# A change to a kernel

A Trainium2 kernel in raw Bass. Each change is traced through the code before it is run; then its result is given, and at the end why.

## The inputs

From the reference program:

~~~python
kernel_name = 'mk_early_fusion_d1_tok_img1024_r4_c33859'
~~~

The reference program's inputs, by name, type and shape:

~~~text
x: float32 [8, 64, 256, 4]
txt: float32 [8, 128, 256]
L0_tok_Wq_w: float32 [64, 64]
L0_tok_Wq_b: float32 [64]
L0_tok_Wk_w: float32 [64, 64]
L0_tok_Wk_b: float32 [64]
L0_tok_Wv_w: float32 [64, 64]
L0_tok_Wv_b: float32 [64]
L0_tok_w_bias: float32 [256, 256]
L0_tok_out_w: float32 [256, 256]
L0_tok_out_b: float32 [256]
L0_tok_ln_g: float32 [256]
L0_tok_ln_b: float32 [256]
L0_tok_local_mask: bool [256, 256]
L0_attn_W_in: float32 [256, 1024]
L0_attn_conv_w: float32 [512, 4]
L0_attn_conv_b: float32 [512]
L0_attn_W_x: float32 [512, 48]
L0_attn_W_dt: float32 [16, 512]
L0_attn_b_dt: float32 [512]
L0_attn_A_log: float32 [512, 16]
L0_attn_D: float32 [512]
L0_attn_W_out: float32 [512, 256]
L0_attn_gamma: float32 [256]
L0_attn_beta: float32 [256]
L0_ffn_norm_w: float32 [256]
L0_ffn_w_macro: float32 [4, 256]
L0_ffn_w_micro: float32 [4, 2, 256]
L0_ffn_w1: float32 [8, 512, 256]
L0_ffn_w2: float32 [8, 256, 512]
~~~

## The kernel

This version passes the check below. Parts that the changes do not touch are left out, as marked.

~~~python
from contextlib import ExitStack
import concourse.bass as bass
from concourse import mybir
F32 = mybir.dt.float32
BF16 = mybir.dt.bfloat16
F16 = mybir.dt.float16
I32 = mybir.dt.int32
ACT = mybir.ActivationFunctionType
ALU = mybir.AluOpType
AX = mybir.AxisListType.X
P = 128
B, F, L, H = 8, 64, 256, 4
LT = 128
D = H * F
T = L + LT
TB = T // P
LB = L // P
KB = D // P
DIN = 2 * D
M = DIN // P
S = 16
R = D // 16
TAPS = 4
G, EPG = 4, 2
E = G * EPG
FF = 512
FB = FF // P
LOOPS = 2
NX = LOOPS * E
LOG = G + E
W_TOP = 2.0 ** 14
LN_EPS, RMS_EPS, TOP_EPS = 1e-5, 1e-6, 1e-9
ROWS = ("out_b", "ln_g", "ln_b", "gamma", "beta")
C_CONV, C_CONVB, C_BDT, C_D, C_A = 0, TAPS, TAPS + 1, TAPS + 2, TAPS + 3
CH = TAPS + 3 + S
BESIDE = [[("project", 0)], [("mix", 0)], [("mix_out", 0)], [("widen", 0)], [("states_in", 0)],
          [("delta", 0)], *[[("scan", 2 * j), ("scan", 2 * j + 1)] for j in range(S // 2)],
          [("mamba_out", 0)], [("route", 0)]]
def schedule(mamba, experts):
    beside = BESIDE if mamba else [[]] * NX
    steps = [("load", 0)] if mamba else []
    if not experts:
        flat = [step for group in beside for step in group]
        steps += [("w1_max", e) for e in range(E // 2)] + flat[:2] + [("w1_max", e) for e in range(E // 2, E)]
        steps += flat[2:4] + [("w1_scale", 0)] + flat[4:7]
        for e in range(E):
            steps += flat[7 + e:8 + e] + [("w1_split", e)]
        return steps + flat[7 + E:] + [("handover", 0)]
    for n in range(NX):
        steps += [("expert", n)] + beside[n]
        if n % E == E - 1:
            steps.append(("last_expert", n))
        if n == E - 1:
            steps.append(("route", 1))
    return steps + [("store", 0)] + ([("handover", 0)] if mamba else [])
def fusion_kernel(nc, x, txt, w_qkv, w_bias_t, mask_t, out_w, rows, w_in, chan, w_x, w_dt, w_out,
                  w_route, norm_w, w1, w2, ident, pick, lower, out):
    with ExitStack() as ctx:
        def sb(name, shape, dt=F32):
            return ctx.enter_context(nc.sbuf_tensor(name, shape, dt))
        def pb(name, shape):
            return ctx.enter_context(nc.psum_tensor(name, shape, F32))
        sems = {}
        def sem(name):
            sems[name] = ctx.enter_context(nc.semaphore(name))
            return sems[name]
        W1 = sb("W1", [P, 2, E, KB, FF], F16)
        W2 = sb("W2", [P, E, FB, D])
        WIN = sb("WIN", [P, KB, 2 * DIN])
        WX = sb("WX", [P, M, P])
        WDT = sb("WDT", [R, DIN])
        WOUT = sb("WOUT", [P, M, D])
        OW = sb("OW", [P, KB, D])
        WQ = sb("WQ", [F + 1, 4 * F])
        EWT = sb("EWT", [P, LB, L])
        ROW = sb("ROW", [P, len(ROWS), D])
        CHAN = sb("CHAN", [P, M, CH])
        WRF = sb("WRF", [P, KB, LOG])
        WR = sb("WR", [P, 2, KB, LOG], F16)
        NW = sb("NW", [P, KB])
        WMAX = sb("WMAX", [P, E + 1, KB])
        TOPW = sb("TOPW", [P, 4])
        WSCALE = sb("WSCALE", [P, KB])
        UNSCALE = sb("UNSCALE", [P, 1])
        IDENT = sb("IDENT", [P, P])
        PICKF = sb("PICKF", [P, 2 * S])
        PICK = sb("PICK", [P, 2 * S], BF16)
        LOWER = sb("LOWER", [P, TB, G * G])
        HALF = sb("HALF", [P, TB])
        X = sb("X", [F + 1, H, L])
        YTT = sb("YTT", [P, KB, L])
# ... lines 92 to 94 left out
        STAT = sb("STAT", [P, TB, 6])
        MV = sb("MV", [P, TB, 2])
        VE = sb("VE", [P, TB])
        RSTD = sb("RSTD", [P, TB])
        U = sb("U", [P, M, T])
        SZ = sb("SZ", [P, M, T])
        DT = sb("DT", [R, T])
        BC3 = sb("BC3", [P, T], BF16)
        HI = sb("HI", [P, T], BF16)
        REST = sb("REST", [P, T])
        DEL = sb("DEL", [P, M, T])
        DU = sb("DU", [P, M, T])
        Y = sb("Y", [P, M, T])
        DA = sb("DA", [P, 2, M, T])
        DB = sb("DB", [P, M, T])
        HS = sb("HS", [P, M, T])
        HC = sb("HC", [P, 2, M, T])
        XB, EX, CONV = DB, HS, HS
        OPE, LNO = HC[:, 0], HC[:, 1]
        scratch = HC[:, :, :, :].rearrange("p a m t -> p (a m t)")
        EK = scratch[:, 0:1024].rearrange("p (b n) -> p b n", b=LB)
        SG = scratch[:, 1024:1536].rearrange("p (b n) -> p b n", b=LB)
        RES = scratch[:, 1536:2048].rearrange("p (b n) -> p b n", b=LB)
        YT = scratch[:, 2048:2560].rearrange("p (b n) -> p b n", b=LB)
        DD = scratch[:, 2560:3072].rearrange("p (b n) -> p b n", b=LB)
        MASK = scratch[:, 0:LB * L].bitcast(I32).rearrange("p (b n) -> p b n", b=LB)
        H2 = sb("H2", [P, TB, D])
        Z = sb("Z", [P, TB, D])
        ZN = sb("ZN", [P, TB, D])
        OUT = scratch[:, 0:TB * D].rearrange("p (b n) -> p b n", b=TB)
        ZNT = sb("ZNT", [P, LOOPS, 2, KB, T], F16)
        HH = sb("HH", [P, 2, FB, T])
        STAGE = HH[:, :, :, :].rearrange("p a f t -> p (a f t)").rearrange("p (s k n) -> p s k n", s=3, k=KB)
        SS = sb("SS", [P, TB])
        SSE = sb("SSE", [P, TB])
        RMS = sb("RMS", [P, TB])
        LG = sb("LG", [P, TB, LOG])
        PR = sb("PR", [P, TB, LOG])
        MX = sb("MX", [P, TB, 1 + G])
        SM = sb("SM", [P, TB, 1 + G])
        RK = sb("RK", [P, 2, TB, G * G])
        RANK = sb("RANK", [P, TB, G])
        TOP = sb("TOP", [P, 6, TB, G])
        TS = sb("TS", [P, 2, TB])
        COMB = sb("COMB", [P, LOOPS, TB, E])
        HP = pb("HP", [P, 2, 512])
        YP = pb("YP", [P, 2, 512])
        MP = pb("MP", [P, 4, 512])
        def y_out(tb):
            return YP[:, tb // 2, (tb % 2) * D:(tb % 2 + 1) * D]
        ZTP = (MP[:, 2:4], HP)
        LGP = (MP[:, 1, D:D + TB * LOG], YP[:, 1, D:D + TB * LOG])
        weights_in = ctx.enter_context(nc.semaphore("weights_in"))
        w2_in = ctx.enter_context(nc.semaphore("w2_in"))
        mask_in = ctx.enter_context(nc.semaphore("mask_in"))
        v_prep = ctx.enter_context(nc.semaphore("v_prep"))
        prepared = ctx.enter_context(nc.semaphore("prepared"))
        prep_chain = ctx.enter_context(nc.semaphore("prep_chain"))
        arrived = ctx.enter_context(nc.semaphore("arrived"))
        go = ctx.enter_context(nc.semaphore("go"))
        sp_seen = ctx.enter_context(nc.semaphore("sp_seen"))
# ... lines 156 to 205 left out
        zn_turned = [sem(f"zn_turned{j}") for j in range(LOOPS)]
        znt_high = [sem(f"znt_high{j}") for j in range(LOOPS)]
        znt_low = [sem(f"znt_low{j}") for j in range(LOOPS)]
        logits_done = [sem(f"logits_done{j}") for j in range(LOOPS)]
        lg_shifted = [sem(f"lg_shifted{j}") for j in range(LOOPS)]
        lg_exped = [sem(f"lg_exped{j}") for j in range(LOOPS)]
        z_made = sem("z_made")
        w1_in = [sem(f"w1_in{j}") for j in range(3)]
        w1_maxed = sem("w1_maxed")
        top_in, top_out = sem("top_in"), sem("top_out")
        w1_scaled = sem("w1_scaled")
        w1_high, w1_timed, w1_low = sem("w1_high"), sem("w1_timed"), sem("w1_low")
        hidden = sem("hidden")
        silued = sem("silued")
        y_done = sem("y_done")
        y_added = sem("y_added")
        out_made = sem("out_made")
        stored = sem("stored")
        first, last = min(s.num for s in sems.values()), max(s.num for s in sems.values())
        assert last - first + 1 == len(sems)
        def run(eng, emit, meet):
            emit(eng, 0, True, False)
            meet(eng, 0)
            with eng.Fori(1, B) as i:
                emit(eng, i, True, True)
                meet(eng, i)
            emit(eng, B, False, True)
        def meet(eng, i):
            eng.drain().then_inc(arrived, 1)
            eng.wait_ge(go, i + 1)
        block = ctx.enter_context(nc.Block())
        @block.sync
        def _(sp):
# ... lines 239 to 244 left out
            for dst, src in loads:
                sp.dma_start(dst, src).then_inc(weights_in, 16)
            def emit(eng, i, mamba, experts):
                for stage, _k in schedule(mamba, experts):
                    if stage == "load":
# ... lines 250 to 273 left out
            def meet_sp(eng, i):
                turn = i + 1 if isinstance(i, int) else eng.snap(i + 1)
                eng.sem_inc(arrived, 1)
                eng.wait_ge(go, turn)
                eng.sem_inc(sp_seen, 1)
            run(sp, emit, meet_sp)
        @block.tensor
        def _(pe):
            pe.wait_ge(prepared, 3)
            def emit(pe, i, mamba, experts):
                def mix_matmul(out_, lhsT, rhs, k, n):
                    return nc.tensor.matmul(out_, lhsT, rhs, start=(k == 0), stop=(k == n - 1))
                def second_layer(n):
                    e = n % E
                    pe.wait_ge(silued, FB * (n + 1))
                    for tb in range(TB):
                        if tb % 2 == 0 and n:
                            pe.wait_ge(y_added, TB * (n - 1) + min(tb + 2, TB))
                        if tb == 2 and n == E:
                            pe.wait_ge(lg_shifted[1], 2)
                        for fb in range(FB):
                            mm = mix_matmul(y_out(tb), HH[:, n % 2, fb, tb * P:(tb + 1) * P], W2[:, e, fb, :], fb, FB)
                        if tb % 2 or tb == TB - 1:
                            mm.then_inc(y_done, 1)
                for stage, k in schedule(mamba, experts):
                    if stage == "project":
# ... lines 300 to 307 left out
                        pe.wait_ge(res_made, LB)
                        pe.wait_ge(q_exped, LB)
                        for tb in range(LB):
                            for s in range(LB):
                                mm = mix_matmul(MP[:, tb, :], EWT[:, s, tb * P:(tb + 1) * P], EK[:, s, :], s, LB)
                            mm.then_inc(mixed, 1)
                    elif stage == "mix_out":
                        pe.wait_ge(yt_made, 1)
                        for kb in range(KB):
                            for tb in range(LB):
                                mm = nc.tensor.transpose(MP[:, 2, kb * L + tb * P:kb * L + (tb + 1) * P],
                                                         YT[:, tb, kb * P:(kb + 1) * P], IDENT[:, :])
                        mm.then_inc(yt_turned, 1)
                        pe.wait_ge(ytt_copied, 1)
                        for tb in range(LB):
                            for kb in range(KB):
                                mm = mix_matmul(MP[:, 3, tb * D:(tb + 1) * D], YTT[:, kb, tb * P:(tb + 1) * P],
                                                OW[:, kb, :], kb, KB)
                        mm.then_inc(out_projected, 1)
                    elif stage == "widen":
                        pe.wait_ge(x2_made, 1)
                        for kb in range(KB):
                            for tb in range(TB):
                                mm = nc.tensor.transpose(MP[:, kb, tb * P:(tb + 1) * P],
                                                         X2[:, tb, kb * P:(kb + 1) * P], IDENT[:, :])
                        mm.then_inc(x2_turned, 1)
                        pe.wait_ge(x2t_copied, 1)
                        for m in range(2 * M):
                            if m >= M:
                                pe.wait_ge(conv_done, m - M + 1)
                            for kb in range(KB):
                                mm = mix_matmul(MP[:, (m + 2) % 4, 0:T], WIN[:, kb, m * P:(m + 1) * P],
                                                X2T[:, kb, :], kb, KB)
                            mm.then_inc(widened, 1)
# ... lines 342 to 384 left out
                            for kb in range(KB):
                                for j, (a, b) in enumerate(((0, 0), (0, 1), (1, 0))):
                                    mm = mix_matmul(LGP[k][:, tb * LOG:(tb + 1) * LOG],
                                                    ZNT[:, k, a, kb, tb * P:(tb + 1) * P],
                                                    WR[:, b, kb, :], 3 * kb + j, 3 * KB)
                        mm.then_inc(logits_done[k], 1)
                    elif stage == "expert":
                        loop = k // E
                        if k == 0:
                            pe.wait_ge(w2_in, 16)
                        for fb in range(FB):
                            n = FB * k + fb
                            if n % (FB * E) >= 2:
                                pe.wait_ge(silued, n - 1)
                            for kb in range(KB):
                                for j, (a, b) in enumerate(((0, 0), (0, 1), (1, 0))):
                                    mm = mix_matmul(HP[:, fb % 2, 0:T], W1[:, a, k % E, kb, fb * P:(fb + 1) * P],
                                                    ZNT[:, loop, b, kb, :], 3 * kb + j, 3 * KB)
                            mm.then_inc(hidden, 1)
                        if k % E:
                            second_layer(k - 1)
                    elif stage == "last_expert":
                        second_layer(k)
            run(pe, emit, meet)
        @block.scalar
        def _(act):
            act.wait_ge(weights_in, 16 * 14)
            act.wait_ge(prep_chain, 1)
            nc.scalar.activation(EWT[:, :, :], EWT[:, :, :], ACT.Exp).then_inc(prepared, 1)
            nc.scalar.activation(CHAN[:, :, C_A:], CHAN[:, :, C_A:], ACT.Exp).then_inc(prep_chain, 1)
            act.wait_ge(prep_chain, 2)
            nc.scalar.mul(CHAN[:, :, C_A:], CHAN[:, :, C_A:], -1.0).then_inc(prepared, 1)
            act.wait_ge(prepared, 3)
            def emit(act, i, mamba, experts):
                for stage, k in schedule(mamba, experts):
                    if stage == "project":
                        for lb in range(LB):
                            act.wait_ge(proj_done, lb + 1)
                            pj = MP[:, 2 * lb:2 * lb + 2, :].rearrange("p b (h n) -> p (b h) n", n=D)
                            nc.scalar.activation(EK[:, lb, D:].rearrange("p (h n) -> p h n", h=H), pj[:, :, F:2 * F],
                                                 ACT.Exp).then_inc(k_exped, 1)
                            nc.scalar.activation(SG[:, lb, :].rearrange("p (h n) -> p h n", h=H), pj[:, :, 0:F],
                                                 ACT.Exp, scale=-1.0).then_inc(q_exped, 1)
                    elif stage == "mix_out":
                        act.wait_ge(yt_turned, 1)
                        nc.scalar.activation(YTT[:, :, :].rearrange("p k t -> p (k t)"), MP[:, 2, :],
                                             ACT.Copy).then_inc(ytt_copied, 1)
                    elif stage == "widen":
                        act.wait_ge(x2_turned, 1)
                        nc.scalar.activation(X2T[:, :, :], MP[:, 0:KB, 0:T], ACT.Copy).then_inc(x2t_copied, 1)
                        for m in range(M):
                            act.wait_ge(conv_done, m + 1)
                            nc.scalar.activation(U[:, m, :], CONV[:, m, :], ACT.Silu).then_inc(u_made, 1)
                        for m in range(M):
                            act.wait_ge(widened, M + m + 1)
                            nc.scalar.activation(SZ[:, m, :], MP[:, (m + 2) % 4, 0:T], ACT.Silu).then_inc(sz_made, 1)
                    elif stage == "states_in":
                        act.wait_ge(dbc_done, 1)
                        nc.scalar.activation(DT[:, :], MP[0:R, 2, 0:T], ACT.Copy).then_inc(dt_copied, 1)
                    elif stage == "delta":
                        act.wait_ge(u_made, M)
                        for m in range(M):
                            act.wait_ge(delta_done, m + 1)
                            nc.scalar.activation(XB[:, m, :], MP[:, (m + 3) % 4, 0:T], ACT.Identity,
                                                 bias=CHAN[:, m, C_BDT:C_BDT + 1]).then_inc(xb_made, 1)
                        act.wait_ge(xb_made, M)
                        nc.scalar.activation(EX[:, :, :], XB[:, :, :], ACT.Abs).then_inc(s_chain, 1)
                        act.wait_ge(s_chain, 1)
                        nc.scalar.activation(EX[:, :, :], EX[:, :, :], ACT.Exp, scale=-1.0).then_inc(ex_made, 1)
                        act.wait_ge(ope_made, 1)
                        nc.scalar.activation(LNO, OPE, ACT.Ln).then_inc(ln_made, 1)
                    elif stage == "scan":
                        if k == 0:
                            act.wait_ge(del_made, 1)
                        if k >= 2:
                            act.wait_ge(scanned, k - 1)
                        for m in range(M):
                            ins = nc.scalar.activation(DA[:, k % 2, m, 1:], DEL[:, m, 1:], ACT.Exp,
                                                       scale=CHAN[:, m, C_A + k:C_A + k + 1])
                        ins.then_inc(da_made, 1)
                    elif stage == "route":
                        if not k:
                            act.wait_ge(z_made, 1)
                        for tb in range(TB):
                            if k:
                                act.wait_ge(y_added, TB * (E - 1) + tb + 1)
                            nc.scalar.activation(ZN[:, tb, :], (Z if k else X2)[:, tb, :], ACT.Square,
                                                 accum_out=SS[:, tb:tb + 1]).then_inc(squares[k], 1)
                        act.wait_ge(zn_turned[k], 1)
                        nc.scalar.activation(ZNT[:, k, 0], ZTP[k][:, :, 0:T], ACT.Copy).then_inc(znt_high[k], 1)
                        act.wait_ge(lg_shifted[k], 2)
                        nc.scalar.activation(PR[:, :, :], LG[:, :, :], ACT.Exp).then_inc(lg_exped[k], 1)
                    elif stage == "expert":
                        if k >= 2:
                            act.wait_ge(y_done, 2 * (k - 1))
                        for fb in range(FB):
                            act.wait_ge(hidden, FB * k + fb + 1)
                            nc.scalar.activation(HH[:, k % 2, fb, :], HP[:, fb % 2, 0:T], ACT.Silu,
                                                 scale=UNSCALE[:, 0:1]).then_inc(silued, 1)
                    elif stage == "w1_split":
                        act.wait_ge(w1_scaled, 1)
                        act.wait_ge(w1_in[(E + k) % 3], 16 * ((E + k) // 3 + 1))
                        for kb in range(KB):
                            nc.scalar.activation(W1[:, 0, k, kb, :], STAGE[:, (E + k) % 3, kb, :], ACT.Copy,
                                                 scale=WSCALE[:, kb:kb + 1]).then_inc(w1_high, 1)
                    elif stage == "handover":
                        act.wait_ge(z_made, 1)
                        if experts:
                            act.wait_ge(out_made, 1)
                        nc.scalar.activation(H2[:, :, :], H1[:, :, :], ACT.Copy).then_inc(h2_copied, 1)
            run(act, emit, meet)
        @block.vector
        def _(dve):
# ... lines 498 to 509 left out
            def emit(dve, i, mamba, experts):
                count = [0]
                def link(ins):
                    count[0] += 1
                    ins.then_inc(v_chain, 1)
                    dve.wait_ge(v_chain, count[0])
                def variance(src, var):
                    for tb in range(TB if src is not None else 0):
                        ins = v.bn_stats(STAT[:, tb, :], src[:, tb, :])
                        if tb < TB - 1:
                            ins.then_inc(v_chain, 1)
                            count[0] += 1
                    link(ins)
                    for tb in range(TB):
                        ins = v.bn_aggr(MV[:, tb, :], STAT[:, tb, :])
                        if tb < TB - 1:
                            ins.then_inc(v_chain, 1)
                            count[0] += 1
                    link(ins)
                    v.tensor_scalar(VE[:, :], MV[:, :, 1], LN_EPS, None, ALU.add).then_inc(var, 1)
                def normalise(dst, src, blocks, rstd):
                    dve.wait_ge(rstd, 1)
                    for tb in range(blocks):
                        ins = v.tensor_scalar(dst[:, tb, :], src[:, tb, :], MV[:, tb, 0:1], RSTD[:, tb:tb + 1],
                                              ALU.subtract, ALU.mult)
                        if tb < blocks - 1:
                            ins.then_inc(v_chain, 1)
                            count[0] += 1
                    return ins
                def add_expert(n):
                    for tb in range(TB):
                        dve.wait_ge(y_done, 2 * n + tb // 2 + 1)
                        if n:
                            dve.wait_ge(y_added, TB * (n - 1) + tb + 1)
                        v.scalar_tensor_tensor(out=Z[:, tb, :], in0=y_out(tb), scalar=COMB[:, n // E, tb, n % E:n % E + 1],
                                               in1=Z[:, tb, :], op0=ALU.mult, op1=ALU.add).then_inc(y_added, 1)
                def wide(ap):
                    return ap.rearrange("p m t -> p (m t)")
                for stage, k in schedule(mamba, experts):
                    if stage == "project":
                        for lb in range(LB):
# ... lines 551 to 556 left out
                            v.tensor_tensor(RES[:, lb, :].rearrange("p (h n) -> p h n", h=H),
                                            ROW[:, 0, :].rearrange("p (h n) -> p h n", h=H),
                                            pj[:, :, 3 * F:4 * F], ALU.add).then_inc(res_made, 1)
                    elif stage == "mix":
                        dve.wait_ge(q_exped, LB)
# ... lines 562 to 571 left out
                        dve.wait_ge(x_in, 32)
                        variance(H1, var1)
                        normalise(X2, H1, LB, rstd1).then_inc(h1_scaled, 1)
                        dve.wait_ge(h1_made, 1)
                        variance(H1, var2)
                        normalise(X2, H1, TB, rstd2).then_inc(x2_made, 1)
                    elif stage == "widen":
                        for m in range(M):
                            dve.wait_ge(widened, m + 1)
                            xin = MP[:, (m + 2) % 4, 0:T]
                            link(v.tensor_scalar(CONV[:, m, :], xin, CHAN[:, m, TAPS - 1:TAPS],
                                                 CHAN[:, m, C_CONVB:C_CONVB + 1], ALU.mult, ALU.add))
                            for j in range(1, TAPS):
# ... lines 585 to 591 left out
                    elif stage == "states_in":
                        dve.wait_ge(dt_copied, 1)
                        for q in (1, 2, 3):
# ... lines 595 to 604 left out
                            link(v.tensor_copy(HI[a:b, :], REST[a:b, :]))
                            v.tensor_tensor(BC3[a:b, :], REST[a:b, :], HI[a:b, :], ALU.subtract).then_inc(bc_split, 1)
                    elif stage == "delta":
                        dve.wait_ge(ex_made, 1)
# ... lines 609 to 656 left out
                    elif stage == "w1_max":
                        dve.wait_ge(w1_in[k % 3], 16 * (k // 3 + 1))
                        v.tensor_reduce(WMAX[:, k, :], STAGE[:, k % 3], AX, ALU.max, apply_absolute_value=True).then_inc(w1_maxed, 1)
                    elif stage == "w1_scale":
                        link(v.tensor_reduce(WMAX[:, E, :], WRF[:, :, :], AX, ALU.max, apply_absolute_value=True))
# ... lines 662 to 664 left out
                        v.tensor_reduce(TOPW[:, 0:1], WMAX[:, :, :].rearrange("p e k -> p (e k)"), AX,
                                        ALU.max, apply_absolute_value=True).then_inc(top_in, 1)
                        dve.wait_ge(top_out, 1)
                        link(v.tensor_scalar(TOPW[:, 1:2], TOPW[:, 1:2], 1e-30, None, ALU.max))
# ... lines 669 to 678 left out
                    elif stage == "route":
                        dve.wait_ge(squares[k], TB)
                        v.tensor_scalar(SSE[:, :], SS[:, :], 1.0 / D, RMS_EPS, ALU.mult, ALU.add).then_inc(ms_made[k], 1)
                        dve.wait_ge(rms_made[k], 1)
                        for tb in range(TB):
                            v.tensor_scalar(ZN[:, tb, :], (Z if k else X2)[:, tb, :], RMS[:, tb:tb + 1], None,
                                            ALU.mult).then_inc(zn_made[k], 1)
                        dve.wait_ge(znt_high[k], 1)
                        v.tensor_tensor(ZNT[:, k, 1], ZTP[k][:, :, 0:T], ZNT[:, k, 0], ALU.subtract)\
                            .then_inc(znt_low[k], 1)
                        dve.wait_ge(logits_done[k], 1)
                        lgp = LGP[k].rearrange("p (b n) -> p b n", b=TB)
                        link(v.tensor_scalar(LG[:, :, :], lgp, UNSCALE[:, 0:1], None, ALU.mult))
                        link(v.tensor_reduce(MX[:, :, 0], LG[:, :, 0:G], AX, ALU.max))
                        link(v.tensor_reduce(MX[:, :, 1:],
                                             LG[:, :, G:].rearrange("p b (g e) -> p b g e", e=EPG), AX, ALU.max))
                        v.tensor_tensor(LG[:, :, 0:G], LG[:, :, 0:G], MX[:, :, 0:1].to_broadcast([P, TB, G]),
                                        ALU.subtract).then_inc(lg_shifted[k], 1)
                        v.tensor_tensor(LG[:, :, G:].rearrange("p b (g e) -> p b g e", e=EPG),
                                        LG[:, :, G:].rearrange("p b (g e) -> p b g e", e=EPG),
                                        MX[:, :, 1:].unsqueeze(3).to_broadcast([P, TB, G, EPG]),
                                        ALU.subtract).then_inc(lg_shifted[k], 1)
                        dve.wait_ge(lg_exped[k], 1)
                        macro = PR[:, :, 0:G]
# ... lines 703 to 727 left out
                        link(v.reciprocal(share, share))
                        link(v.tensor_tensor(lead, lead, share, ALU.mult))
                        link(v.tensor_tensor(weight, lead, kept, ALU.mult))
                        link(v.tensor_tensor(second, micro[:, :, :, 1], micro[:, :, :, 0], ALU.is_gt))
                        comb = COMB[:, k].rearrange("p b (g e) -> p b g e", e=EPG)
                        link(v.tensor_tensor(comb[:, :, :, 1], second, weight, ALU.mult))
                        link(v.tensor_tensor(comb[:, :, :, 0], weight, comb[:, :, :, 1], ALU.subtract))
                    elif stage == "expert":
                        if k % E:
                            add_expert(k - 1)
                    elif stage == "last_expert":
                        add_expert(k)
                    elif stage == "store":
                        dve.wait_ge(y_added, TB * NX)
                        v.tensor_tensor(OUT[:, :, :], H2[:, :, :], Z[:, :, :], ALU.add).then_inc(out_made, 1)
                    elif stage == "handover":
                        if experts:
# ... lines 745 to 748 left out
        def _(pool):
            pool.wait_ge(prepared, 3)
            def emit(pool, i, mamba, experts):
                g = nc.gpsimd
                def power(dst, src, var, rstd, n):
                    pool.wait_ge(var, n)
                    g.tensor_tensor(dst, src, HALF[:, :], ALU.pow).then_inc(rstd, 1)
                for stage, k in schedule(mamba, experts):
                    if stage == "mix_out":
                        power(RSTD[:, :], VE[:, :], var1, rstd1, 1)
                        pool.wait_ge(h1_scaled, 1)
                        g.tensor_tensor(H1[:, 0:LB, :], X2[:, 0:LB, :], ROW[:, 1:2, :].to_broadcast([P, LB, D]),
                                        ALU.mult).then_inc(g_chain, 1)
                        pool.wait_ge(g_chain, 1)
                        g.tensor_tensor(H1[:, 0:LB, :], H1[:, 0:LB, :], ROW[:, 2:3, :].to_broadcast([P, LB, D]),
                                        ALU.add).then_inc(h1_made, 1)
                        power(RSTD[:, :], VE[:, :], var2, rstd2, 1)
                    elif stage == "states_in":
                        pool.wait_ge(u_made, M)
                        for m in range(M):
                            g.tensor_scalar(Y[:, m, :], U[:, m, :], CHAN[:, m, C_D:C_D + 1], None, ALU.mult)\
                                .then_inc(y_started, 1)
                        pool.wait_ge(y_started, M)
                    elif stage == "scan":
                        pool.wait_ge(hc_made, k + 1)
                        if k:
                            pool.wait_ge(y_summed, k)
                        g.tensor_tensor(Y[:, :, :], Y[:, :, :], HC[:, k % 2], ALU.add).then_inc(y_summed, 1)
                    elif stage == "mamba_out":
                        power(RSTD[:, :], VE[:, :], var3, rstd3, 1)
                        power(RSTD[:, :], VE[:, :], var4, rstd4, 1)
                    elif stage == "route":
                        power(RMS[:, :], SSE[:, :], ms_made[k], rms_made[k], 1)
                    elif stage == "w1_scale":
                        pool.wait_ge(top_in, 1)
                        g.partition_all_reduce(TOPW[:, 1:2], TOPW[:, 0:1], P, bass.bass_isa.ReduceOp.max)\
                            .then_inc(top_out, 1)
                    elif stage == "w1_split":
                        pool.wait_ge(w1_high, KB * (k + 1))
                        slot = STAGE[:, (E + k) % 3]
                        for kb in range(KB):
                            g.tensor_scalar(slot[:, kb, :], slot[:, kb, :], WSCALE[:, kb:kb + 1], None,
                                            ALU.mult).then_inc(w1_timed, 1)
                        pool.wait_ge(w1_timed, KB * (k + 1))
                        g.tensor_tensor(W1[:, 1, k], slot, W1[:, 0, k], ALU.subtract).then_inc(w1_low, 1)
            def meet_pool(pool, i):
                pool.wait_ge(arrived, 4)
                pool.drain()
                pool.sem_clear(range(first, last + 1))
                pool.sem_clear(arrived)
                pool.sem_inc(go, 1)
            run(pool, emit, meet_pool)
def _blocks(a, p=P):
    import numpy as np
    return np.ascontiguousarray(np.moveaxis(a.reshape(-1, p, *a.shape[1:]), 0, 1))
def kernel(**inputs):
# ... lines 805 to 853 left out
    args = [nc.dram_tensor(f"in_{k}", v.shape, mybir.dt.from_np(v.dtype), kind="ExternalInput").ap()
            for k, v in arrays.items()]
    args.append(nc.dram_tensor("out_h", (B, T, D), F32, kind="ExternalOutput").ap())
# ... lines 857 to 860 left out
~~~

## The check

Each version is built for the chip and then run in the instruction-level simulator with its race detector on. The run must end, and the outputs must be finite and agree with the reference within bounds. A version can fail by a data race, a semaphore race, a deadlock, NaN or inf, wrong values, a read of memory that it has not written, or a refusal by the build. The simulator fills memory that was never written with NaN and refuses most reads of bytes that still belong to an earlier tile.

## Change 1, to the kernel above

~~~diff
--- before.py
+++ after.py
@@ -33,26 +33,37 @@
 ROWS = ("out_b", "ln_g", "ln_b", "gamma", "beta")
 C_CONV, C_CONVB, C_BDT, C_D, C_A = 0, TAPS, TAPS + 1, TAPS + 2, TAPS + 3
 CH = TAPS + 3 + S
-BESIDE = [[("project", 0)], [("mix", 0)], [("mix_out", 0)], [("widen", 0)], [("states_in", 0)],
-          [("delta", 0)], *[[("scan", 2 * j), ("scan", 2 * j + 1)] for j in range(S // 2)],
-          [("mamba_out", 0)], [("route", 0)]]
 def schedule(mamba, experts):
-    beside = BESIDE if mamba else [[]] * NX
+    head = ["project", "mix", "turn_mixed", "mix_out", None, "turn_x2", "widen_x", "widen_z", "states_in", "delta"]
+    head = [[(name, 0)] if name else [] for name in head]
+    scans = [[("scan", k)] for k in range(S)]
+    tail = [[("mamba_out", 0)], [], [("route", 0), ("weigh", 0)]]
+    if not experts:
+        steps = [("load", 0)] + sum(head, [])
+        for k in range(S):
+            steps += scans[k] + [("w1_max", k) if k < E else ("w1_split", k - E)]
+            if k == E - 1:
+                steps.append(("w1_scale", 0))
+        return steps + sum(tail, []) + [("handover", 0)]
+    first, second = [("up", 0)], [("up", E), ("weigh", 1)]
+    for n in range(1, E):
+        first += [("up", n), ("down", n - 1)]
+        second += [("up", E + n), ("down", E + n - 1)]
+    first += [("down", E - 1), ("route", 1)]
+    second += [("down", 2 * E - 1)]
+    beside = head + [[]] + scans[0:3] + [[]] * (len(first) - len(head) - 4)
+    beside += scans[3:4] + [scans[4][:]] + [scans[5] + scans[6]] + scans[7:]
+    beside += [[]] + tail
+    if not mamba:
+        beside = []
     steps = [("load", 0)] if mamba else []
-    if not experts:
-        flat = [step for group in beside for step in group]
-        steps += [("w1_max", e) for e in range(E // 2)] + flat[:2] + [("w1_max", e) for e in range(E // 2, E)]
-        steps += flat[2:4] + [("w1_scale", 0)] + flat[4:7]
-        for e in range(E):
-            steps += flat[7 + e:8 + e] + [("w1_split", e)]
-        return steps + flat[7 + E:] + [("handover", 0)]
-    for n in range(NX):
-        steps += [("expert", n)] + beside[n]
-        if n % E == E - 1:
-            steps.append(("last_expert", n))
-        if n == E - 1:
-            steps.append(("route", 1))
-    return steps + [("store", 0)] + ([("handover", 0)] if mamba else [])
+    both = first + second
+    for n in range(max(len(both), len(beside))):
+        steps += both[n:n + 1]
+        if n == len(both) - 1:
+            steps.append(("store", 0))
+        steps += beside[n] if n < len(beside) else []
+    return steps + ([("handover", 0)] if mamba else [])
 def fusion_kernel(nc, x, txt, w_qkv, w_bias_t, mask_t, out_w, rows, w_in, chan, w_x, w_dt, w_out,
                   w_route, norm_w, w1, w2, ident, pick, lower, out):
     with ExitStack() as ctx:
@@ -100,8 +111,6 @@
         SZ = sb("SZ", [P, M, T])
         DT = sb("DT", [R, T])
         BC3 = sb("BC3", [P, T], BF16)
-        HI = sb("HI", [P, T], BF16)
-        REST = sb("REST", [P, T])
         DEL = sb("DEL", [P, M, T])
         DU = sb("DU", [P, M, T])
         Y = sb("Y", [P, M, T])
@@ -117,6 +126,8 @@
         RES = scratch[:, 1536:2048].rearrange("p (b n) -> p b n", b=LB)
         YT = scratch[:, 2048:2560].rearrange("p (b n) -> p b n", b=LB)
         DD = scratch[:, 2560:3072].rearrange("p (b n) -> p b n", b=LB)
+        REST = scratch[:, 2048:2048 + T]
+        HI = scratch[:, 2560:2560 + T // 2].bitcast(BF16)
         MASK = scratch[:, 0:LB * L].bitcast(I32).rearrange("p (b n) -> p b n", b=LB)
         H2 = sb("H2", [P, TB, D])
         Z = sb("Z", [P, TB, D])
@@ -136,6 +147,7 @@
         RANK = sb("RANK", [P, TB, G])
         TOP = sb("TOP", [P, 6, TB, G])
         TS = sb("TS", [P, 2, TB])
+        YS = sb("YS", [P, TB, D])
         COMB = sb("COMB", [P, LOOPS, TB, E])
         HP = pb("HP", [P, 2, 512])
         YP = pb("YP", [P, 2, 512])
@@ -209,6 +221,7 @@
         logits_done = [sem(f"logits_done{j}") for j in range(LOOPS)]
         lg_shifted = [sem(f"lg_shifted{j}") for j in range(LOOPS)]
         lg_exped = [sem(f"lg_exped{j}") for j in range(LOOPS)]
+        weighed = [sem(f"weighed{j}") for j in range(LOOPS)]
         z_made = sem("z_made")
         w1_in = [sem(f"w1_in{j}") for j in range(3)]
         w1_maxed = sem("w1_maxed")
@@ -218,6 +231,7 @@
         hidden = sem("hidden")
         silued = sem("silued")
         y_done = sem("y_done")
+        y_scaled = sem("y_scaled")
         y_added = sem("y_added")
         out_made = sem("out_made")
         stored = sem("stored")
@@ -287,8 +301,10 @@
                     e = n % E
                     pe.wait_ge(silued, FB * (n + 1))
                     for tb in range(TB):
-                        if tb % 2 == 0 and n:
-                            pe.wait_ge(y_added, TB * (n - 1) + min(tb + 2, TB))
+                        if tb % 2 == 0 and n % E:
+                            pe.wait_ge(y_scaled, TB * (n - 1 - n // E) + min(tb + 2, TB))
+                        if tb == 0 and n == E:
+                            pe.wait_ge(y_added, TB * n)
                         if tb == 2 and n == E:
                             pe.wait_ge(lg_shifted[1], 2)
                         for fb in range(FB):
@@ -311,28 +327,30 @@
                             for s in range(LB):
                                 mm = mix_matmul(MP[:, tb, :], EWT[:, s, tb * P:(tb + 1) * P], EK[:, s, :], s, LB)
                             mm.then_inc(mixed, 1)
-                    elif stage == "mix_out":
+                    elif stage == "turn_mixed":
                         pe.wait_ge(yt_made, 1)
                         for kb in range(KB):
                             for tb in range(LB):
                                 mm = nc.tensor.transpose(MP[:, 2, kb * L + tb * P:kb * L + (tb + 1) * P],
                                                          YT[:, tb, kb * P:(kb + 1) * P], IDENT[:, :])
                         mm.then_inc(yt_turned, 1)
+                    elif stage == "mix_out":
                         pe.wait_ge(ytt_copied, 1)
                         for tb in range(LB):
                             for kb in range(KB):
                                 mm = mix_matmul(MP[:, 3, tb * D:(tb + 1) * D], YTT[:, kb, tb * P:(tb + 1) * P],
                                                 OW[:, kb, :], kb, KB)
                         mm.then_inc(out_projected, 1)
-                    elif stage == "widen":
+                    elif stage == "turn_x2":
                         pe.wait_ge(x2_made, 1)
                         for kb in range(KB):
                             for tb in range(TB):
                                 mm = nc.tensor.transpose(MP[:, kb, tb * P:(tb + 1) * P],
                                                          X2[:, tb, kb * P:(kb + 1) * P], IDENT[:, :])
                         mm.then_inc(x2_turned, 1)
+                    elif stage in ("widen_x", "widen_z"):
                         pe.wait_ge(x2t_copied, 1)
-                        for m in range(2 * M):
+                        for m in range(M) if stage == "widen_x" else range(M, 2 * M):
                             if m >= M:
                                 pe.wait_ge(conv_done, m - M + 1)
                             for kb in range(KB):
@@ -388,7 +406,7 @@
                                                     ZNT[:, k, a, kb, tb * P:(tb + 1) * P],
                                                     WR[:, b, kb, :], 3 * kb + j, 3 * KB)
                         mm.then_inc(logits_done[k], 1)
-                    elif stage == "expert":
+                    elif stage == "up":
                         loop = k // E
                         if k == 0:
                             pe.wait_ge(w2_in, 16)
@@ -401,9 +419,7 @@
                                     mm = mix_matmul(HP[:, fb % 2, 0:T], W1[:, a, k % E, kb, fb * P:(fb + 1) * P],
                                                     ZNT[:, loop, b, kb, :], 3 * kb + j, 3 * KB)
                             mm.then_inc(hidden, 1)
-                        if k % E:
-                            second_layer(k - 1)
-                    elif stage == "last_expert":
+                    elif stage == "down":
                         second_layer(k)
             run(pe, emit, meet)
         @block.scalar
@@ -425,16 +441,18 @@
                                                  ACT.Exp).then_inc(k_exped, 1)
                             nc.scalar.activation(SG[:, lb, :].rearrange("p (h n) -> p h n", h=H), pj[:, :, 0:F],
                                                  ACT.Exp, scale=-1.0).then_inc(q_exped, 1)
-                    elif stage == "mix_out":
+                    elif stage == "turn_mixed":
                         act.wait_ge(yt_turned, 1)
                         nc.scalar.activation(YTT[:, :, :].rearrange("p k t -> p (k t)"), MP[:, 2, :],
                                              ACT.Copy).then_inc(ytt_copied, 1)
-                    elif stage == "widen":
+                    elif stage == "turn_x2":
                         act.wait_ge(x2_turned, 1)
                         nc.scalar.activation(X2T[:, :, :], MP[:, 0:KB, 0:T], ACT.Copy).then_inc(x2t_copied, 1)
+                    elif stage == "widen_x":
                         for m in range(M):
                             act.wait_ge(conv_done, m + 1)
                             nc.scalar.activation(U[:, m, :], CONV[:, m, :], ACT.Silu).then_inc(u_made, 1)
+                    elif stage == "widen_z":
                         for m in range(M):
                             act.wait_ge(widened, M + m + 1)
                             nc.scalar.activation(SZ[:, m, :], MP[:, (m + 2) % 4, 0:T], ACT.Silu).then_inc(sz_made, 1)
@@ -472,9 +490,19 @@
                                                  accum_out=SS[:, tb:tb + 1]).then_inc(squares[k], 1)
                         act.wait_ge(zn_turned[k], 1)
                         nc.scalar.activation(ZNT[:, k, 0], ZTP[k][:, :, 0:T], ACT.Copy).then_inc(znt_high[k], 1)
+                    elif stage == "weigh":
                         act.wait_ge(lg_shifted[k], 2)
                         nc.scalar.activation(PR[:, :, :], LG[:, :, :], ACT.Exp).then_inc(lg_exped[k], 1)
-                    elif stage == "expert":
+                    elif stage == "down" and k % E < E - 1:
+                        for tb in range(TB):
+                            act.wait_ge(y_done, 2 * k + tb // 2 + 1)
+                            if k:
+                                act.wait_ge(y_added, TB * (k - 1) + tb + 1)
+                            if k == E and tb == 0:
+                                act.wait_ge(weighed[1], 1)
+                            nc.scalar.activation(YS[:, tb, :], y_out(tb), ACT.Copy,
+                                                 scale=COMB[:, k // E, tb, k % E:k % E + 1]).then_inc(y_scaled, 1)
+                    elif stage == "up":
                         if k >= 2:
                             act.wait_ge(y_done, 2 * (k - 1))
                         for fb in range(FB):
@@ -539,8 +567,7 @@
                 def add_expert(n):
                     for tb in range(TB):
                         dve.wait_ge(y_done, 2 * n + tb // 2 + 1)
-                        if n:
-                            dve.wait_ge(y_added, TB * (n - 1) + tb + 1)
+                        dve.wait_ge(y_added, TB * n)
                         v.scalar_tensor_tensor(out=Z[:, tb, :], in0=y_out(tb), scalar=COMB[:, n // E, tb, n % E:n % E + 1],
                                                in1=Z[:, tb, :], op0=ALU.mult, op1=ALU.add).then_inc(y_added, 1)
                 def wide(ap):
@@ -575,7 +602,7 @@
                         dve.wait_ge(h1_made, 1)
                         variance(H1, var2)
                         normalise(X2, H1, TB, rstd2).then_inc(x2_made, 1)
-                    elif stage == "widen":
+                    elif stage == "widen_x":
                         for m in range(M):
                             dve.wait_ge(widened, m + 1)
                             xin = MP[:, (m + 2) % 4, 0:T]
@@ -686,6 +713,7 @@
                         dve.wait_ge(znt_high[k], 1)
                         v.tensor_tensor(ZNT[:, k, 1], ZTP[k][:, :, 0:T], ZNT[:, k, 0], ALU.subtract)\
                             .then_inc(znt_low[k], 1)
+                    elif stage == "weigh":
                         dve.wait_ge(logits_done[k], 1)
                         lgp = LGP[k].rearrange("p (b n) -> p b n", b=TB)
                         link(v.tensor_scalar(LG[:, :, :], lgp, UNSCALE[:, 0:1], None, ALU.mult))
@@ -731,11 +759,8 @@
                         link(v.tensor_tensor(second, micro[:, :, :, 1], micro[:, :, :, 0], ALU.is_gt))
                         comb = COMB[:, k].rearrange("p b (g e) -> p b g e", e=EPG)
                         link(v.tensor_tensor(comb[:, :, :, 1], second, weight, ALU.mult))
-                        link(v.tensor_tensor(comb[:, :, :, 0], weight, comb[:, :, :, 1], ALU.subtract))
-                    elif stage == "expert":
-                        if k % E:
-                            add_expert(k - 1)
-                    elif stage == "last_expert":
+                        v.tensor_tensor(comb[:, :, :, 0], weight, comb[:, :, :, 1], ALU.subtract).then_inc(weighed[k], 1)
+                    elif stage == "down" and k % E == E - 1:
                         add_expert(k)
                     elif stage == "store":
                         dve.wait_ge(y_added, TB * NX)
@@ -777,6 +802,12 @@
                     elif stage == "mamba_out":
                         power(RSTD[:, :], VE[:, :], var3, rstd3, 1)
                         power(RSTD[:, :], VE[:, :], var4, rstd4, 1)
+                    elif stage == "down" and k % E < E - 1:
+                        for tb in range(TB):
+                            pool.wait_ge(y_scaled, TB * (k - k // E) + tb + 1)
+                            if k:
+                                pool.wait_ge(y_added, TB * (k - 1) + tb + 1)
+                            g.tensor_tensor(Z[:, tb, :], Z[:, tb, :], YS[:, tb, :], ALU.add).then_inc(y_added, 1)
                     elif stage == "route":
                         power(RMS[:, :], SSE[:, :], ms_made[k], rms_made[k], 1)
                     elif stage == "w1_scale":
~~~

### Trace

1. Hunks in order.
   - `schedule` is rewritten: the stages split into `turn_mixed`/`mix_out`, `turn_x2`/`widen_x`/`widen_z`, `up`/`down`, `route`/`weigh`, and the w1 stages move beside the scans.
   - `REST` and `HI` become views of `scratch` (the bytes of HC).
   - `YS` [P, TB, D], `weighed[0..1]` and `y_scaled` are added.
   - PE: `second_layer` waits on `y_scaled`, or on `y_added` at n = E; stage names change.
   - ACT: a `down` stage scales YP into YS; the exp goes to `weigh`.
   - DVE: `add_expert` runs only for k = 7 and 15; `weigh` is split off; the last COMB write increments `weighed`.
   - Pool: a `down` stage adds YS to Z.

2. The schedule by hand. `first` = up0, (up1, down0) … (up7, down6), down7, route1: 17 entries. `second` = up8, weigh1, (up9, down8) … (up15, down14), down15: 17. So `both` has 34. `beside` is 10 + 1 + 3 + (17-10-4 = 3) = 17, then scan3, scan4, scan5+6, scan7..15 (12 entries), one empty, mamba_out, an empty one, route0+weigh0: 33 in all. Index 32 is down14, route0, weigh0; index 33 is down15 then store; handover follows. Every scan appears once, in order. With `mamba` false `beside` is empty and the store still comes at n = 33. With `experts` false there are eight w1_max, w1_scale after scan7, eight w1_split, then the tail.

3. Can the orders deadlock? Every engine walks one list, so a wait on an earlier or the same stage cannot close a cycle unless a stage is cyclic inside. In `down` k the flow is PE `y_done`, ACT `y_scaled`, Pool `y_added`. ACT's up k waits `y_done` 2(k-1): up2 wants 2, and down0 stands before it; up8 wants 14, down6 before it; up15 wants 28, down13 before it. `widen_z` on PE waits `conv_done`, made in `widen_x`. PE's down8 waits `lg_shifted[1]`, made in weigh1 at index 18, before down8 at 20. Those waits all point backwards. The SP body (250 to 273) is left out, so its w1 loads cannot be followed; w1_max k and w1_split k still consume slots in the old order.

4. Counts of `y_scaled`. ACT adds 3 for each k with k % 8 < 7: 21 after k = 6, 42 after k = 14. PE at n = 1 waits 3·0+2 = 2, then 3; n = 7 waits 20, 21; n = 9 waits 3·(9-1-1)+2 = 23, then 24; n = 15 waits 41, 42. Each covers exactly the blocks of expert n-1 in the bank about to be written. Pool waits 3(k - k//8)+tb+1: k = 0 gives 1, k = 8 gives 22, k = 14 ends at 42. The numbers agree.

5. Can different increments meet a `y_added` wait? Pool makes 1..21. DVE at n = 7 waits `y_added, TB * n` = 21, then makes 22..24. Could Pool at k = 8 add 25 early, since it waits only 22+tb? It also waits `y_scaled` 22, which needs `y_done` 17, and PE's down8 first waits `y_added` ≥ TB·8 = 24. So Pool follows all three DVE increments. DVE at n = 15 waits 45, after Pool's last. Store waits 48. No mix is possible.

6. PSUM banks. y_out(0) and y_out(1) share YP bank 0, y_out(2) lies in bank 1. ACT reads bank 0 after `2*k + tb//2 + 1`, that is after tb = 1, while PE may write only bank 1; the reuse waits of step 4 guard the rest. The PSUM page of the Trainium skill makes any two engines on one bank and quadrant a collision, so the logits in bank 1, columns 256 to 291, matter: route1 follows down7 through Z, DVE reads them in weigh1, and PE's tb = 2 of down8 waits for `lg_shifted[1]`. ACT's first read of bank 1 comes later still. HP in route1: up7's reads end before `silued` 32, which down7 needed.

7. YS and Z. ACT rewrites YS[tb] after `y_added` ≥ 3(k-1)+tb+1, so Pool's previous read is over; at k = 8 it waits 22, beyond Pool's 21. Pool's Z[tb] add waits the same number for its own prior write, which the GPSIMD page of the skill wants as a semaphore across Q7 cores. Do route1's readers of Z (ACT Square, DVE multiply) finish before Pool writes Z at k = 8? Pool needs ACT's k = 8 scaling, which waits `weighed[1]`, produced after both. Ordered. Pool's operands are SBUF only, and ACT reads PSUM, so both are legal; `ACT.Copy` with a pointer scale is already used for W1.

8. COMB. The removed `link` on the even columns is replaced by `weighed[k]`. ACT waits `weighed[1]` at k = 8, tb = 0, and stays behind it. DVE's `add_expert(15)` reads column 7, whose write is linked. COMB[:, 0] is rewritten in weigh0 after DVE waited `y_added` 21, hence after ACT's loop-0 reads; its first reader is in the next iteration, past `meet`. LG and PR: weigh0 on DVE follows its own `lg_exped[1]` wait.

9. REST and HI. REST is columns 2048 to 2431, inside YT; HI is 2560 to 2751, 192 words read as 384 bf16, inside DD. YT's reader is PE in `turn_mixed`; DVE reaches `states_in` through `dt_copied`, which depends on that chain. DD belongs to `mix`. The next writer is `LNO` (1536 to 3071) by ACT, after `ope_made`, which DVE issues after `states_in`; the skill gives VectorE strict FIFO. HC[:, 0] and REST do not overlap. Lines 595 to 604, which fill REST and HI, are left out; the shapes and dtypes remain as before.

10. Space. YS adds 3072 bytes, and HI 768 plus REST 1536 go: net +768. The printed tensors come to about 201,200 after the change; X2, H1 and X2T in the omitted lines, if of natural size, add 9216, giving roughly 211,200 with small tensors included. Correction: the 201,200 should be about 202,000, so that the sum is about 211,200. The SBUF page leaves about 208 KiB. Rounding the small tensors up to 32 bytes costs some 350, so it fits narrowly. Three semaphores join through `sem`, so the contiguous range assertion holds.

11. Moved stages. `widen_x` uses banks 2, 3, 0, 1 after `x2t_copied`; `widen_z` reuses each after `conv_done` m-3. `v_chain` counting stays sequential on DVE. Route0's write of ZN on ACT follows its own `zn_turned[1]` wait.

12. Weighing: no fault was met. The riskiest access is Pool's `g.tensor_tensor(Z[:, tb, :], …)` at k = 8 beside DVE's three loop-0 closing adds; PE's `pe.wait_ge(y_added, TB * n)` at n = E closes it. What remains is the omitted SP body and the narrow space. The forecast is a pass.

Verdict before the run: it passes the check (chance of passing: 86 in 100).

### Result

The version passed the check.

## Why change 1 passed

A near version failed with a semaphore race:

~~~text
SemaphoreRace: DVE (I-3352) waits for semaphore $196 y_added >= 20, which can be met by Pool (I-3957) (incremented it to 20) and also by DVE (I-3349) (incremented it to 22): on hardware the wait may pass after either.
~~~

From that version to this one:

~~~diff
--- before.py
+++ after.py
@@ -568,6 +568,5 @@
                     for tb in range(TB):
                         dve.wait_ge(y_done, 2 * n + tb // 2 + 1)
-                        if n:
-                            dve.wait_ge(y_added, TB * (n - 1) + tb + 1)
+                        dve.wait_ge(y_added, TB * n)
                         v.scalar_tensor_tensor(out=Z[:, tb, :], in0=y_out(tb), scalar=COMB[:, n // E, tb, n % E:n % E + 1],
                                                in1=Z[:, tb, :], op0=ALU.mult, op1=ALU.add).then_inc(y_added, 1)
~~~

`y_added` now has two writers: Pool counts 1 to 21 in experts 0 to 6, and DVE makes 22 to 24 in `add_expert(7)`. The easiest place to break is DVE's own loop there.

The line that keeps it right is `dve.wait_ge(y_added, TB * n)`. At n = 7 it asks for 21 before the first DVE increment, so all of Pool's increments have landed. At n = 15 it asks for 45, which is 21 + 3 + 21.

The near version waited `TB * (n - 1) + tb + 1`, that is 19, 20, 21. After 19, DVE could finish block 0 and increment while Pool's 20th was still pending. The wait for 20 at tb = 1 could then be met by DVE's own increment. This is the message's pair: Pool, which brought the count to 20, and DVE, which brought it to 22 in that run.

The rule behind the message: an increment that a wait does not count must be ordered after the wait or after the increments that the wait counts. At the other handover, Pool in expert 8 follows DVE's 24, because PE's `pe.wait_ge(y_added, TB * n)` at n = E precedes the `y_done` that ACT and then Pool need.

On a chip. No chip run of this version is shown, and a pass in the simulator leaves that open.

The trace in hindsight. The forecast was right. Step 5 decided it: DVE at n = 7 waits 21, then makes 22 to 24, and at n = 15 waits 45. Step 7 stretches the Q7 rule, which is about one core reading what another wrote: in Pool's adds to `Z` each core reads only its own partitions, so that rule does not ask for this wait. Step 12 ranks the Pool side at expert 8 as riskiest, while the near version broke on the DVE side at expert 7, which step 5 also closes. Step 3 left the SP body open, step 9 the lines that fill `REST` and `HI`, and step 10 guessed the sizes of `X2`, `H1` and `X2T`. The pass settles these doubts for the check: the version builds, fits and ends. The sum recounts to 201,988 bytes printed, 211,204 with the guess.

To carry over. When a semaphore that one engine incremented gets a second incrementing engine, check for each wait that every increment it does not count is ordered after the wait or after the increments it counts, since a per-block threshold can be met by the second engine's own increments.
